# A change to a kernel

A Trainium2 kernel in Tile. Each change is traced through the code before it is run; then its result is given, and at the end why.

## The kernel

This version passes the check below. Parts that the changes do not touch are left out, as marked.

~~~python
from contextlib import ExitStack
import numpy as np
import concourse.bass as bass
import concourse.tile as tile
from concourse import mybir
from concourse.masks import make_identity
F32 = mybir.dt.float32
AF = mybir.ActivationFunctionType
ALU = mybir.AluOpType
AX = mybir.AxisListType
PSUM = bass.MemoryType.PSUM
DRAM = bass.MemoryType.DRAM
B, H, W, C = 4, 56, 56, 128
TOK = H * W
P = 2 * W
NT = TOK // P
GT = 4
NG = NT // GT
GW = GT * P
NH, HD = 4, 32
# ... lines 21 to 28 left out
HALF = TOK // 2
NE = 8
EC, HID, KT = 64, 512, 8
# ... lines 32 to 34 left out
LOTS = (2, 3)
# ... lines 36 to 39 left out
AHEAD = 3
# ... lines 41 to 43 left out
class Env:
# ... lines 45 to 92 left out
    def normalise(self, out, b, t, mv, rs):
        self.nc.vector.tensor_scalar(
            out, self.x[b][:, t, :], mv[:, t, 0:1], rs[:, t : t + 1], ALU.subtract, ALU.mult
        )
    def transposed(self, psum, xn):
        ps = psum.tile([128, 512], F32, tag="one", name="xT_ps")
# ... lines 99 to 101 left out
def neighbourhood_of_any_scores(env: Env):
    for b in range(1, B):
        env.fetch(b)
    with ExitStack() as ctx:
# ... lines 106 to 109 left out
        sp = ctx.enter_context(tc.tile_pool(name="a_small", bufs=2))
        wp = ctx.enter_context(tc.tile_pool(name="a_work", bufs=3))
        ps2 = ctx.enter_context(tc.tile_pool(name="a_ps2", bufs=2, space=PSUM))
        ps1 = ctx.enter_context(tc.tile_pool(name="a_ps1", bufs=4, space=PSUM))
# ... lines 114 to 156 left out
        for b in range(B):
            x = env.x[b]
            mv, rs = env.stats(sp, b)
            for g in range(NG):
                xn = wp.tile([P, GT, C], F32, tag="xn", name="xn")
                for j in range(GT):
                    env.normalise(xn[:, j, :], b, g * GT + j, mv, rs)
                ps = env.transposed(ps1, xn)
# ... lines 165 to 179 left out
                q_ps = ps1.tile([128, 512], F32, tag="one", name="q_ps")
# ... lines 181 to 186 left out
                k_ps = ps1.tile([128, 512], F32, tag="one", name="k_ps")
# ... lines 188 to 196 left out
            for u0 in range(0, WP // 2, 4):
                n = min(4, WP // 2 - u0)
                v_ps = ps1.tile([128, 4, C], F32, tag="one", name="v_ps")
# ... lines 200 to 208 left out
            def scores(t, pair, total):
                s_ps = ps2.tile([P, 2, 512], F32, tag="two", name="s_ps")
                for j in range(2):
                    n = 2 * pair + j
# ... lines 213 to 221 left out
                nc.vector.tensor_tensor(
                    s, s_ps[:, :, :KW], bias[:, 2 * pair : 2 * pair + 2, :], ALU.add
# ... lines 224 to 227 left out
                for j in range(2):
                    n = 2 * pair + j
# ... lines 230 to 237 left out
            def values(t, pair, e, o_ps):
                for j in range(2):
                    n = 2 * pair + j
                    eT_ps = ps1.tile([KC, 4, P], F32, tag="one", name="eT_ps")
# ... lines 242 to 265 left out
            def projected(t, o):
                oT_ps = ps1.tile([128, 512], F32, tag="one", name="oT_ps")
# ... lines 268 to 272 left out
                y_ps = ps1.tile([128, 512], F32, tag="one", name="y_ps")
# ... lines 274 to 276 left out
            steps = [(t, pair) for t in range(NT) for pair in range(2)]
            for i in range(len(steps) + 1):
                if i < len(steps):
                    t, pair = steps[i]
                    if pair == 0:
                        totals[t] = sp.tile([P, NH], F32, tag="total", name="total", bufs=3)
                    ahead[i] = scores(t, pair, totals[t])
                if i == 0:
                    continue
                t, pair = steps[i - 1]
                if pair == 0:
                    o_ps = ps1.tile([128, 512], F32, tag="one", name="o_ps")
                values(t, pair, ahead.pop(i - 1), o_ps)
                if pair == 0 and done is not None:
                    projected(*done)
                if pair == 1:
# ... lines 293 to 295 left out
            for g in range(NG):
                tiles = slice(g * GT, (g + 1) * GT)
                xn = wp.tile([P, GT, C], F32, tag="xn", name="xn")
                for j in range(GT):
                    env.normalise(xn[:, j, :], b, g * GT + j, mv, rs)
# ... lines 301 to 306 left out
                ps = env.transposed(ps1, xn)
# ... lines 308 to 310 left out
                for k in range(4):
                    h_ps = ps1.tile([128, 512], F32, tag="one", name="h_ps")
# ... lines 313 to 316 left out
                f_ps = ps1.tile([P, GT, C], F32, tag="one", name="f_ps")
# ... lines 318 to 327 left out
def head_norms(env, psum, pool, w, b_q, b_k, heads):
    nc = env.nc
    sq = pool.tile([128, 2 * C], F32, tag="sq", name="sq")
    nc.vector.tensor_tensor(sq, w[:, 0 : 2 * C], w[:, 0 : 2 * C], ALU.mult)
    part = pool.tile([128, 2 * NH], F32, tag="part", name="part")
    nc.vector.tensor_reduce(part, sq.rearrange("p (n d) -> p n d", d=HD), AX.X, ALU.add)
# ... lines 334 to 336 left out
    n_ps = psum.tile([128, 512], F32, tag="one", name="n_ps")
    nc.tensor.matmul(n_ps[:1, 0 : 2 * NH], env.ones[:, 0:1], part, start=True, stop=True)
# ... lines 339 to 343 left out
def neighbourhood_of_safe_scores(env: Env, f, first, others):
    with ExitStack() as ctx:
# ... lines 346 to 348 left out
        sp = ctx.enter_context(tc.tile_pool(name="n_small", bufs=3))
        wp = ctx.enter_context(tc.tile_pool(name="n_work", bufs=2))
        ps1 = ctx.enter_context(tc.tile_pool(name="n_ps1", bufs=2, space=PSUM))
# ... lines 352 to 373 left out
        for i in range(3):
            q = cp.tile([128, 8, WP], F32, tag=f"q{i}", name=f"q{i}")
            nc.gpsimd.memset(q, 0.0)
            q_pads.append(q)
        stripes = [(b, s) for b in range(B) for s in range(NG)]
# ... lines 379 to 381 left out
        held = [{} for _ in range(n)]
        statistics = [{} for _ in range(B)]
# ... lines 384 to 396 left out
        def ahead(i):
# ... lines 398 to 405 left out
            elif s == NG - 1:
                rs, off = roots(all_of["mv"], NT)
                for s2 in range(NG):
                    of = slice(s2 * GT, (s2 + 1) * GT)
                    held[b * NG + s2]["norm"] = rs[:, of], off[:, of]
# ... lines 411 to 423 left out
        def tokens(i):
            ps = env.transposed(ps1, held[i]["xn"])
            nc.scalar.copy(
                by_rows(xnT_all, i), ps.rearrange("p (r j c) -> p r j c", r=8, c=8)
            )
        def keys(i):
            k_ps = ps1.tile([128, 512], F32, tag="one", name="k_ps")
# ... lines 431 to 439 left out
        def queries(i):
            q_ps = ps1.tile([128, 512], F32, tag="one", name="q_ps")
# ... lines 442 to 450 left out
        def values(i):
            k0, k1, n = key_rows(i)
            held[i]["v"] = v = wp.tile([KB, NB, C], F32, tag="v", name="v", bufs=1)
            for j0 in range(0, NB, 4):
                m = min(4, NB - j0)
                v_ps = ps1.tile([KB, 4, C], F32, tag="one", name="v_ps")
# ... lines 457 to 494 left out
        def start_sums(i):
            s = stripes[i][1]
            for name, pad in (("d", pad_w), ("o", pad_v)):
                ps = pso.tile([128, 8, 64], F32, tag=name, name=f"{name}_ps")
                held[i][name] = ps
                if s in (0, NG - 1):
# ... lines 501 to 505 left out
                for side, c0 in enumerate((0, W - 3)):
                    nc.tensor.matmul(
                        ps[:, :, c0 : c0 + 3], pad, beside[:, side, :],
                        start=(side == 0), stop=False, skip_group_check=True,
                    )
        def add_blocks(i, half):
# ... lines 512 to 516 left out
            for j in range(j0, j1):
                c0, c1 = max(0, 8 * j - 3), min(W, 8 * j + 11)
                at = c0 - (8 * j - 3)
                for h in range(NH):
                    ch = slice(HD * h, HD * (h + 1))
                    nc.tensor.matmul(
                        o_ps[ch, :, c0:c1], v[:n, j, ch], e[:, h, j - j0, :, at : at + c1 - c0],
                        start=False, stop=(j == NB - 1), skip_group_check=True,
                    )
                for h in range(NH):
                    ch = slice(HD * h, HD * (h + 1))
                    nc.tensor.matmul(
                        d_ps[ch, :, c0:c1], env.ones[:n, 0:HD],
                        e[:, h, j - j0, :, at : at + c1 - c0],
# ... lines 531 to 536 left out
        def project(i):
            oT = held[i].pop("oT")
            held[i]["y"] = y_ps = ps1.tile([P, GT, C], F32, tag="one", name="y_ps")
# ... lines 540 to 557 left out
        def mlp_tokens(i):
            held[i]["zT"] = zT = wp.tile([128, GW], F32, tag="zT", name="zT", bufs=1)
            nc.scalar.copy(zT, env.transposed(ps1, held[i]["xn"]))
# ... lines 561 to 572 left out
        def mlp_out(i):
            h = held[i]["h"]
            held[i]["f"] = f_ps = ps1.tile([P, GT, C], F32, tag="one", name="f_ps")
# ... lines 576 to 588 left out
        def constants():
# ... lines 590 to 596 left out
        def late_constants():
            b_ps = ps1.tile([128, 512], F32, tag="one", name="b_ps")
            for k in range(4):
                nc.tensor.matmul(
                    b_ps[:, k : k + 1], w_fc1[:, k * 128 : (k + 1) * 128], ln2_b,
                    start=True, stop=True,
                )
            v_ps = ps1.tile([128, 512], F32, tag="one", name="bv_ps")
            nc.tensor.transpose(v_ps[:, :P], b_v, env.ident[:P, :P])
            b_vT = sp.tile([128, 1], F32, tag="b_vT", name="b_vT", bufs=1)
            nc.vector.tensor_copy(b_vT, v_ps[:, 0:1])
            nc.vector.tensor_tensor(b_fc1, b_fc1, b_ps[:, 0:4], ALU.add)
            nc.vector.tensor_scalar(w_fc1, w_fc1, ln2_w, None, ALU.mult)
# ... lines 610 to 625 stand in the diff
            nc.scalar.activation(one, env.ones[:, 0:1], func)
        with tc.manual_schedule(
            engines={mybir.EngineType.PE, mybir.EngineType.DVE, mybir.EngineType.Activation}
        ):
            ahead(0)
            xns = [normalised(0, held[0]["norm"])]
            ahead(1)
            xns.append(normalised(1, held[1]["norm"]))
            for i in range(2):
                held[i]["xn"] = xns[i]
                tokens(i)
                if i == 0:
                    constants()
# ... lines 639 to 642 left out
            for i in range(-1, n + 2):
                new, now, past, older = i + 1 < n, 0 <= i < n, 0 <= i - 1 < n, 0 <= i - 2
                more = i + 3 < n
                late = i > NG + 1
                if past:
                    held[i - 1]["xn"] = normalised(i - 1, held[i - 1]["norm"])
                if more:
# ... lines 650 to 654 left out
                fill(late, "some")
# ... lines 656 to 665 left out
                if more:
                    tokens(i + 3)
                if new:
                    weights(i + 1, 1)
                if more:
# ... lines 671 to 677 left out
                if i < 0:
                    late_constants()
                if past:
                    table(AF.Gelu)
                    mlp_hidden(i - 1)
                if now:
                    second_norm(i)
                if new:
                    start_sums(i + 1)
                    add_blocks(i + 1, 0)
                for _ in range(3):
                    if pending < n and pending <= i + NG + 4:
# ... lines 690 to 695 stand in the diff
    v = pool.tile([p, n], F32, tag="v_eps", name="v_eps")
    nc.vector.tensor_scalar(v, var, 1e-5, None, ALU.add)
    r = pool.tile([p, n], mybir.dt.int32, tag="guess", name="guess")
    nc.vector.tensor_scalar(r, v.bitcast(mybir.dt.int32), 1, None, ALU.logical_shift_right)
    nc.vector.tensor_tensor(r, env.magic[:p, :n], r, ALU.subtract)
    y = r.bitcast(F32)
    t = pool.tile([p, n], F32, tag="newton", name="newton")
    for i in range(3):
        nc.vector.tensor_tensor(t, y, y, ALU.mult)
        nc.vector.scalar_tensor_tensor(t, t, -0.5, v, ALU.mult, ALU.mult)
        out = y if into is None or i < 2 else into
        nc.vector.scalar_tensor_tensor(out, t, 1.5, y, ALU.add, ALU.mult)
    return out
class Flow:
    def __init__(self, env, ctx, inner=None):
        tc = env.tc
        self.psum = ctx.enter_context(tc.tile_pool(name="f_ps", bufs=3, space=PSUM))
        self.ps_scores = ctx.enter_context(tc.tile_pool(name="f_ps_s", bufs=3, space=PSUM))
        self.ps_sums = ctx.enter_context(tc.tile_pool(name="f_ps_o", bufs=2, space=PSUM))
        self.const = (inner or ctx).enter_context(tc.tile_pool(name="f_const", bufs=1))
        self.small = (inner or ctx).enter_context(tc.tile_pool(name="f_small", bufs=2))
        self.work = (inner or ctx).enter_context(tc.tile_pool(name="f_work", bufs=2))
    def one(self, shape, name):
        return self.psum.tile(shape, F32, tag="one", name=name)
def norms(env, small, b):
    nc = env.nc
    out = {}
    def group(g):
        if g == 0:
            out["st"] = small.tile([P, NT, 6], F32, tag="ln_st", name="ln_st")
            out["mv"] = small.tile([P, NT, 2], F32, tag="ln_mv", name="ln_mv")
        for t in range(g * GT, (g + 1) * GT):
            nc.vector.bn_stats(out["st"][:, t, :], env.x[b][:, t, :])
            nc.vector.bn_aggr(out["mv"][:, t, :], out["st"][:, t, :])
    def root():
        mv = out["mv"]
        out["rs"] = rs = inverse_root(env, small, mv[:, :, 1])
# ... lines 733 to 742 stand in the diff
        self.env, self.is_late = env, late
        nc = env.nc
        cp = ctx.enter_context(env.tc.tile_pool(name="s_const", bufs=1, side="right"))
        self.gates_w = cp.tile([128, 3, C], F32, tag="gates_w", name="gates_w")
        self.gates_b = cp.tile([128, 4, 2], F32, tag="gates_b", name="gates_b")
        self.late = cp.tile([128, 1], F32, tag="late", name="late")
        self.group = cp.tile([128, C], F32, tag="group", name="group")
        self.tiny = cp.tile([128, 1], F32, tag="tiny", name="tiny")
        nc.gpsimd.memset(self.tiny, 1e-8)
        self.fa = cp.tile([128, 3, HALF], F32, tag="fa", name="fa")
        self.fb = cp.tile([128, 2, HALF], F32, tag="fb", name="fb")
        self.fa2 = self.fa[:, 2, :]
        self.taps = cp.tile([WAVES, 2, 2, C2], F32, tag="taps", name="taps")
# ... lines 756 to 762 stand in the diff
        nc.sync.dma_start(self.gates_b, ins["gates_b"])
        nc.sync.dma_start(self.group, ins["groups"])
        nc.sync.dma_start(self.late, ins["L0_conv_b_fc2"].unsqueeze(1))
        def constants():
            nc.vector.tensor_scalar(
                self.gates_b[:, 0, :], self.gates_b[:, 0, :], 2.0, None, ALU.add
            )
            nc.vector.tensor_scalar(self.group, self.group, 1.0 / (TOK * GC), None, ALU.mult)
            nc.vector.tensor_scalar(
                self.taps[64:WAVES, :, 1, :], self.taps[64:WAVES, :, 1, :], -1.0, None, ALU.mult
            )
            if not self.is_late:
                nc.vector.memset(self.late, 0.0)
# ... lines 776 to 778 left out
        def products(c0):
            cols = slice(c0, c0 + n)
            nc.sync.dma_start(
                waves, ins["waves"].rearrange("w (k t) -> w k t", k=2)[:, :, cols]
            )
            for i, out in enumerate((self.fa[:, 0:2], self.fb)):
                f_ps = psum.tile([128, 2, n], F32, tag="one", name="f_ps")
                for j in range(2):
                    for k, side in enumerate(self.SIDES):
                        nc.tensor.matmul(
                            f_ps[side, j, :], self.taps[:, i, j, :], waves[:, k, :],
                            start=True, stop=True,
                        )
                nc.scalar.copy(out[:, :, cols], f_ps)
            nc.scalar.activation(self.fa2[:, cols], self.fa[:, 0, cols], AF.Square)
            nc.scalar.activation(mag, self.fa[:, 1, cols], AF.Square)
        def squared(c0):
            fa2 = self.fa2[:, c0 : c0 + n]
            nc.vector.tensor_tensor(fa2, fa2, mag, ALU.add)
        def magnitudes(c0):
            fa2 = self.fa2[:, c0 : c0 + n]
            nc.scalar.activation(mag, fa2, AF.Sqrt, bias=self.tiny)
            nc.scalar.activation(gain, mag, AF.Sigmoid)
        def scaled(c0):
            fa, fa2 = self.fa[:, 0:2, c0 : c0 + n], self.fa2[:, c0 : c0 + n]
            nc.vector.tensor_scalar(mag, mag, 1e-8, None, ALU.add)
            nc.vector.reciprocal(mag, mag)
            nc.vector.scalar_tensor_tensor(gain, gain, 0.95, mag, ALU.mult, ALU.mult)
            nc.vector.tensor_tensor(
                fa, fa, gain.unsqueeze(1).to_broadcast([128, 2, n]), ALU.mult
# ... lines 809 to 820 stand in the diff
        def over_group(sums):
            ps = psum.tile([128, 512], F32, tag="one", name="g_ps")
            n = sums.shape[1]
            nc.tensor.matmul(ps[:, :n], self.group, sums, start=True, stop=True)
            out = sp.tile([128, 1], F32, tag="mean", name="mean", bufs=4)
            nc.vector.tensor_reduce(out, ps[:, :n], AX.X, ALU.add)
            return out
        def tokens(g):
            if g == 0:
                held["sums"] = sp.tile([128, NG], F32, tag="sums", name="sums")
            nc.scalar.activation(
                xT[:, g * GW : (g + 1) * GW],
                env.transposed(psum, x[:, g * GT : (g + 1) * GT, :]),
                AF.Identity,
                bias=self.late,
                accum_out=held["sums"][:, g : g + 1],
            )
        def mean():
            held["mean"] = over_group(held["sums"])
            held["minus"] = sp.tile([128, 1], F32, tag="minus", name="minus")
            nc.vector.tensor_scalar(held["minus"], held["mean"], -1.0, None, ALU.mult)
            held["squares"] = sp.tile([128, NG], F32, tag="squares", name="squares")
        def squares(g):
            scratch = self.parts[:, 0:2, :].rearrange("p r n -> p (r n)")
            nc.scalar.activation(
                scratch, xT[:, g * GW : (g + 1) * GW], AF.Square,
                bias=held["minus"], accum_out=held["squares"][:, g : g + 1],
            )
        def root():
            held["root"] = inverse_root(env, sp, over_group(held["squares"]))
        def normalise(k):
            part = xT[:, k * HALF // 2 : (k + 1) * HALF // 2]
            nc.vector.tensor_scalar(
                part, part, held["mean"], held["root"], ALU.subtract, ALU.mult
            )
        def unit(t0):
            n = UT * P
            cols = slice(t0 * P, t0 * P + n)
            places = {
                "forget": (0, 2), "h": (2, 4), "let_in": (4, 6), "delta": (6, 8), "td": (4, 8),
                "e": (8, 10), "sq": (8, 10), "one_e": (10, 12), "xs": (16, 18), "ab": (10, 12),
                "p1": (12, 14), "p2": (14, 16), "gd": (12, 16), "pq": (16, 18),
                "d2": (18, 19), "t2": (19, 20), "sq2": (20, 21), "kk": (18, 19), "rest": (19, 20),
# ... lines 864 to 867 left out
            def products(a, c):
                nc.vector.tensor_tensor(v["p1"], twice(a[:, 0]), c, ALU.mult)
                nc.vector.tensor_tensor(v["p2"], twice(a[:, 1]), c, ALU.mult)
            def complex_sum(out):
                p1, p2 = v["p1"], v["p2"]
                nc.vector.tensor_tensor(out[:, 0], p1[:, 0], p2[:, 1], ALU.subtract)
                nc.vector.tensor_tensor(out[:, 1], p1[:, 1], p2[:, 0], ALU.add)
            def gate(i, out, func):
                g_ps = psum.tile([128, 2, n], F32, tag="one", name="g_ps")
                for r in range(2):
                    for k, side in enumerate(sides):
                        at = k * HALF + t0 * P
# ... lines 880 to 885 left out
                        out[:, r], g_ps[:, r], func, bias=self.gates_b[:, i, r : r + 1]
                    )
            def delta():
                gate(2, v["delta"], AF.Identity)
                e = v["e"]
                nc.scalar.activation(e, v["delta"], AF.Abs)
                nc.scalar.activation(e, e, AF.Exp, scale=-1.0)
                nc.scalar.activation(v["one_e"], e, AF.Identity, bias=env.ones[:, 0:1])
            def turned():
                for r, part in enumerate(sides):
                    for k, side in enumerate(sides):
                        at = k * HALF + t0 * P
                        nc.scalar.copy(v["xs"][side, r, :], xT[part, at : at + n])
# ... lines 899 to 905 stand in the diff
                nc.vector.tensor_tensor(e, e, one_e, ALU.add)
            def source_gate():
                h, e = v["h"], v["e"]
                nc.vector.scalar_tensor_tensor(e, e, 0.1, v["let_in"], ALU.mult, ALU.mult)
                nc.vector.tensor_tensor(h, h, e, ALU.mult)
            def parts(*at):
                i, j = at
                return self.parts[:, i : j + 1 : j - i, :]
            def traces():
                td, forget = v["td"], v["forget"]
                nc.vector.tensor_tensor(td[:, 0], forget[:, 0], forget[:, 1], ALU.add)
                nc.vector.tensor_tensor(td[:, 1], forget[:, 0], forget[:, 1], ALU.mult)
                nc.vector.tensor_tensor(td[:, 0:2], td[:, 0:2], self.fa[:, 0::2, cols], ALU.mult)
            def fourths():
                td, t2, ab = v["td"], v["t2"], v["ab"]
                at = places["sq"][0], places["d2"][0]
                nc.vector.tensor_tensor(parts(*at), td[:, 0:2], td[:, 0:2], ALU.mult)
                nc.vector.scalar_tensor_tensor(
                    t2[:, 0], td[:, 1], -2.0, v["sq"][:, 0], ALU.mult, ALU.add
# ... lines 925 to 927 left out
            def fourths_trace():
# ... lines 929 to 935 left out
                nc.vector.tensor_tensor(v["sq"][:, 1], td[:, 2], td[:, 2], ALU.mult)
            def sums():
                td, sq, gd = v["td"], v["sq"], v["gd"]
                ts, ds = td[:, 0::2], td[:, 1::2]
                nc.vector.scalar_tensor_tensor(gd[:, 1::2], ts, 1.0, ds, ALU.add, ALU.mult)
                nc.vector.tensor_tensor(sq, sq, ds, ALU.subtract)
                nc.vector.scalar_tensor_tensor(gd[:, 0::2], sq, 1.0, ts, ALU.add, ALU.add)
            def sums_of_fourths():
# ... lines 944 to 949 left out
                nc.vector.scalar_tensor_tensor(
                    v["rest"][:, 0], gd[:, 1], -1.0, ab[:, 0], ALU.add, ALU.mult
                )
            def product_of_sums():
# ... lines 954 to 958 left out
            def pair():
                td, pq, rest = v["td"], v["pq"], v["rest"]
                nc.vector.tensor_tensor(rest[:, 0], td[:, 0], rest[:, 0], ALU.subtract)
                nc.vector.tensor_tensor(pq[:, 0], pq[:, 0], rest[:, 0], ALU.add)
# ... lines 963 to 966 left out
            def result():
                h, mh, pq = v["h"], v["sq"], v["pq"]
                nc.vector.tensor_tensor(mh, mh, v["forget"], ALU.mult)
                nc.vector.tensor_tensor(mh, mh, twice(pq[:, 0]), ALU.mult)
            def result_sum():
                h, mh, pq = v["h"], v["sq"], v["pq"]
# ... lines 973 to 979 left out
            def turned_back():
                back["y"] = y_ps = psum.tile([P, UT, 2, C], F32, tag="one", name="y_ps")
                for r in range(2):
                    for t in range(UT):
                        nc.tensor.transpose(
                            y_ps[:, t, r, :], v["h"][:, r, t * P : (t + 1) * P], env.ident
                        )
            def added():
                for r in range(2):
                    into = x.rearrange("p (k t) c -> p k t c", k=2)[:, :, t0 : t0 + UT, sides[r]]
                    nc.vector.tensor_tensor(
                        into,
                        into,
                        back["y"][:, :, r, :].rearrange("p t (k c) -> p k t c", k=2),
# ... lines 994 to 1028 stand in the diff
    def __init__(self, env, ctx, flow):
        self.env, self.flow = env, flow
        nc, ins = env.nc, env.ins
        cp = ctx.enter_context(env.tc.tile_pool(name="m_const", bufs=1, side="right"))
        self.big = ctx.enter_context(env.tc.tile_pool(name="m_big", bufs=1, side="right"))
        self.small = ctx.enter_context(env.tc.tile_pool(name="m_small", bufs=1, side="right"))
        self.experts = env.load(cp, "experts", ins["L2_ffn_expert_w"].rearrange("e d c -> d e c"))
        self.expert_b = env.load(cp, "expert_b", ins["L2_ffn_expert_b"])
        self.router = env.load(cp, "router", ins["L2_ffn_router_w"])
        self.router_b = env.row(cp, "router_b", ins["L2_ffn_router_b"])
        self.early = cp.tile([P, NE], F32, tag="early", name="early")
        for i in range(NE):
            nc.gpsimd.memset(self.early[:, i : i + 1], float(NE - i))
    def pieces(self, b):
# ... lines 1043 to 1049 left out
        def likeliest(p):
# ... lines 1051 to 1054 left out
            nc.vector.tensor_tensor(
                at, at, self.early.unsqueeze(1).to_broadcast(full), ALU.mult
            )
            first = sp.tile([P, NT], F32, tag="first", name="first")
            nc.vector.tensor_reduce(first, at, AX.X, ALU.max)
            nc.vector.tensor_tensor(at, at, over_experts(first), ALU.is_equal)
            return at
        def tokens(g):
            if g == 0:
                held["xnT"] = self.big.tile([128, TOK], F32, tag="xnT", name="xnT")
            xn = flow.work.tile([P, GT, C], F32, tag="xn", name="xn")
            for j in range(GT):
                t = g * GT + j
                nc.vector.tensor_scalar(
                    xn[:, j, :], x[:, t, :], norm["mv"][:, t, 0:1], norm["rs"][:, t : t + 1],
                    ALU.subtract, ALU.mult,
                )
            nc.vector.tensor_copy(
                held["xnT"][:, g * GW : (g + 1) * GW], env.transposed(flow.psum, xn)
            )
# ... lines 1075 to 1095 left out
        def top():
            p = held["p"]
            held["top"] = first = likeliest(p)
            rest = sp.tile(full, F32, tag="rest", name="rest")
            nc.vector.scalar_tensor_tensor(rest, first, -2.0, p, ALU.mult, ALU.add)
            held["rest"] = rest
        def gates():
            p, first = held["p"], held["top"]
            second = likeliest(held["rest"])
            held["gate"] = gate = sp.tile(full, F32, tag="gate", name="gate")
            nc.vector.tensor_tensor(gate, first, second, ALU.add)
# ... lines 1107 to 1142 left out
        out = take + [lambda g=g: tokens(g) for g in range(NG)] + [logits, top, gates]
        for g in range(NG):
            out.append(lambda g=g: biases(g))
            for t in range(g * GT, (g + 1) * GT):
                for e0 in range(0, NE, 4):
                    out.append(lambda t=t, e0=e0: some(t, e0))
        return out
class Attention:
    def __init__(self, env, ctx, flow, soft):
# ... lines 1152 to 1157 left out
        cp, ps = flow.const, flow.psum
        self.w_out = {}
        if soft is not None:
# ... lines 1161 to 1163 left out
    def kernel_weights(self):
        env, cp, ps, held = self.env, self.flow.const, self.flow.psum, {}
# ... lines 1166 to 1181 left out
    def prepare(self, kind, b, norm, g):
# ... lines 1183 to 1190 left out
        env.evacuate(self.xnT[:, g * GW : (g + 1) * GW], env.transposed(flow.psum, xn))
# ... lines 1192 to 1196 left out
        for k in tiles:
            parts.setdefault(key_tile(k)[1], []).append(k)
# ... lines 1199 to 1272 left out
    def run(self, mains, first, background, trail):
        nc, flow = self.env.nc, self.flow
        steps = [(i, g, k) for i in range(len(mains)) for g in range(NG) for k in range(NK)]
        z, ahead, sums, done = {}, [], None, None
        norm, following = first, None
        def begin(i, g):
            z[i, g] = self.queries(mains[i][0], g)
        for g in range(NG):
            self.prepare(*mains[0], norm, g)
            if g == 0:
                begin(0, 0)
        early = AHEAD + 6
        for at in range(-AHEAD, len(steps)):
            if 0 < at + early < len(steps) and steps[at + early][2] == 0:
                begin(*steps[at + early][:2])
            if at + AHEAD < len(steps):
                i, g, k = steps[at + AHEAD]
                ahead.append(self.weights(*mains[i], z[i, g], k))
# ... lines 1291 to 1294 left out
            if (g, k) == (0, 0):
                pieces, following, after = background(i)
                count, spent = len(pieces), 0
                tails = trail(i)
            if k == 0:
                sums = flow.ps_sums.tile([128, 512], F32, tag="o", name="o_ps")
            n = key_tile(k)[1]
            nc.tensor.matmul(
                sums[:, :GW], self.keep[:n, k, :], ahead.pop(0), start=(k == 0), stop=(k == NK - 1)
            )
            if k == 2 and done is not None:
                self.finish(*done)
            if tails is not None and g > 0 and k in TRAIL:
                tails[g - 1][TRAIL.index(k)]()
            if k == NK - 1:
                done = kind, b, g, sums
            while spent < count and spent < count * (g * NK + k + 1) // ((NG - 1) * NK):
                pieces[spent]()
                spent += 1
            if (g, k) == (NG - 2, NK - 1):
                after()
            if g == NG - 1 and i + 1 < len(mains):
                for g2 in range(NG):
# ... lines 1318 to 1320 left out
        if tails is not None:
            run_all(tails[NG - 1])
# ... lines 1323 to 1325 left out
def centred(env, pool, name, src):
    t = env.load(pool, name, src)
    mean = pool.tile([src.shape[0], 1], F32, tag="row_mean", name="row_mean")
    env.nc.vector.tensor_reduce(mean, t, AX.X, ALU.add)
    env.nc.vector.tensor_scalar(mean, mean, 1.0 / C, None, ALU.mult)
    env.nc.vector.tensor_scalar(t, t, mean, None, ALU.subtract)
    return t
def product(env, pool, psum, name, a, c, scale=1.0):
    ps = psum.tile([128, 512], F32, tag="one", name="w_ps")
# ... lines 1335 to 1339 left out
def value_weights(env, pool, psum, w, bias=None):
    nc = env.nc
    w_v = centred(env, pool, "w_v", w)
    ps = psum.tile([128, 512], F32, tag="one", name="w_ps")
# ... lines 1344 to 1346 left out
    if bias is None:
# ... lines 1348 to 1352 left out
class ExpertChoice:
    def __init__(self, env, ctx, flow):
# ... lines 1355 to 1375 left out
        self.small = ctx.enter_context(env.tc.tile_pool(name="e_small", bufs=2, side="right"))
# ... lines 1377 to 1381 left out
    def pieces(self, b):
# ... lines 1383 to 1388 left out
        def tokens(g):
            if g == 0:
                for name, n in (("st", 6), ("mv", 2)):
                    held[name] = sp.tile([P, NT, n], F32, tag=f"ln_{name}", name=f"ln_{name}")
                held["rs"] = sp.tile([P, NT], F32, tag="c_rs", name="c_rs")
                held["best"] = sp.tile([2 * EC, NG * KT], F32, tag="best", name="best")
            st, mv, rs = held["st"], held["mv"], held["rs"]
            tiles = slice(g * GT, (g + 1) * GT)
            for t in range(g * GT, (g + 1) * GT):
                nc.vector.bn_stats(st[:, t, :], x[:, t, :])
                nc.vector.bn_aggr(mv[:, t, :], st[:, t, :])
            nc.vector.tensor_copy(rs[:, tiles], inverse_root(env, sp, mv[:, tiles, 1]))
            held["xn"] = xn = self.work.tile([P, GT, C], F32, tag="xn", name="xn")
            for j in range(GT):
                t = g * GT + j
                nc.vector.tensor_scalar(
                    xn[:, j, :], x[:, t, :], mv[:, t, 0:1], rs[:, t : t + 1],
                    ALU.subtract, ALU.mult,
                )
        def turned(g):
            held["zT"] = zT = self.work.tile([128, GW], F32, tag="zT", name="zT")
            nc.vector.tensor_copy(zT, env.transposed(flow.psum, held["xn"]))
# ... lines 1411 to 1457 left out
        def pooled():
            p = held["pooled"]
            mean = sp.tile([2 * EC, 1], F32, tag="c_mean", name="c_mean")[rows]
            nc.vector.tensor_reduce(mean, p, AX.X, ALU.add)
            nc.vector.tensor_scalar(mean, mean, 1.0 / C, None, ALU.mult)
            nc.vector.tensor_scalar(p, p, mean, inverse, ALU.subtract, ALU.mult)
# ... lines 1464 to 1468 left out
        groups = [
            [lambda g=g: tokens(g), lambda g=g: turned(g), lambda g=g: logits(g)]
            for g in range(NG)
        ]
        rest = [choose]
        for g in range(NG):
            rest += [lambda g=g: weighed(g), lambda g=g: pool(g), lambda g=g: gather(g)]
        return groups, rest + [pooled]
    def experts(self, ctx, pools):
        env, nc, flow = self.env, self.env.nc, self.flow
        self.late = ctx.enter_context(env.tc.tile_pool(name="e_late", bufs=2))
        self.outs = [
            self.late.tile([2 * EC, C], F32, tag=f"out{i}", name=f"out{i}", bufs=1) for i in range(2)
# ... lines 1482 to 1485 left out
        def first(q):
            h_ps = flow.one([128, 512], "h_ps")
            for i in range(ET):
                at = (ET * q + i) * B
                nc.tensor.matmul(
                    h_ps[32 * i : 32 * (i + 1), :], self.pooledT[:, at : at + 32],
                    self.lots[q][:, 0, i, :], start=True, stop=True,
                )
            h[q] = self.late.tile([128, HID], F32, tag="c_h", name="c_h")
            nc.scalar.copy(h[q], h_ps)
        def turned(q):
# ... lines 1497 to 1499 left out
            g[q] = self.late.tile([128, HC, ET, 32], F32, tag="c_g", name="c_g")
# ... lines 1501 to 1508 left out
        def second(q):
# ... lines 1510 to 1517 left out
            found = self.late.tile([128, C], F32, tag="found", name="found")
# ... lines 1519 to 1523 left out
        for q in range(NQ + 2):
            if q < NQ:
                first(q)
            if 0 < q <= NQ:
                turned(q - 1)
# ... lines 1529 to 1533 left out
    def scatter(self):
        env, nc, flow = self.env, self.env.nc, self.flow
        for pair in range(2):
            out = self.outs[pair]
            bias = self.late.tile([2 * EC, C], F32, tag="c_bias", name="c_bias")
            nc.vector.tensor_scalar(bias, self.bias2, self.inverse[pair], None, ALU.mult)
            nc.vector.scalar_tensor_tensor(
                out, out, self.inverse[pair], bias, ALU.mult, ALU.add
            )
            for g in range(NG):
# ... lines 1544 to 1548 left out
                for j in range(GT):
                    t = g * GT + j
                    for half in range(2):
                        rows = slice(half * EC, (half + 1) * EC)
                        nc.tensor.matmul(
                            ys[half][:, j, :], self.taken[pair][rows, t * P : (t + 1) * P],
                            out[rows], start=True, stop=True,
                        )
                for half in range(2):
                    b = 2 * pair + half
# ... lines 1559 to 1563 left out
def neighbour_tables(rpb):
# ... lines 1565 to 1577 left out
    return {
        "rpb_bands": bands.reshape(2, KB, NH, 8, QC),
        "rpb_heads": np.repeat(rpb.T, HD, axis=1),
        "outside": out.reshape(K7 * K7, NG, GW)[:, [0, NG - 1]].astype(np.float32),
# ... lines 1582 to 1596 left out
def normalised_transposed(env, xnT, b, small, work, psum, keep=None):
    mv, rs = env.stats(small, b)
    for g in range(NG):
        tiles = slice(g * GT, (g + 1) * GT)
        xn = work.tile([P, GT, C], F32, tag="xn", name="xn") if keep is None else keep[:, tiles, :]
        for j in range(GT):
            env.normalise(xn[:, j, :], b, g * GT + j, mv, rs)
        env.evacuate(xnT[:, g * GW : (g + 1) * GW], env.transposed(psum, xn))
def transposed_weights(env, pool, psum, name, src):
    t = env.load(pool, f"{name}_rows", src)
    ps = psum.tile([128, 512], F32, tag="one", name="w_ps")
# ... lines 1608 to 1611 left out
def softmax_of_any_scores(env: Env):
    with ExitStack() as ctx:
# ... lines 1614 to 1616 left out
        sp = ctx.enter_context(tc.tile_pool(name="g_small", bufs=2))
        wp = ctx.enter_context(tc.tile_pool(name="g_work", bufs=2))
        ps1 = ctx.enter_context(tc.tile_pool(name="g_ps1", bufs=6, space=PSUM))
        pso = ctx.enter_context(tc.tile_pool(name="g_pso", bufs=2, space=PSUM))
        w_q = transposed_weights(env, cp, ps1, "w_q", ins["L2_attn_Wq"])
        w_k = transposed_weights(env, cp, ps1, "w_k", ins["L2_attn_Wk"])
        w_v = transposed_weights(env, cp, ps1, "w_v", ins["L2_attn_Wv"])
# ... lines 1624 to 1627 left out
        for b in range(B):
            x = env.x[b]
            xnT = bp.tile([128, TOK], F32, tag="xnT", name="xnT")
            normalised_transposed(env, xnT, b, sp, wp, ps1)
# ... lines 1632 to 1634 left out
            for g in range(NG):
                cols = slice(g * GW, (g + 1) * GW)
                q_ps = ps1.tile([128, 512], F32, tag="one", name="q_ps")
                nc.tensor.matmul(q_ps[:, :GW], w_q, xnT[:, cols], start=True, stop=True)
                nc.scalar.activation(qT[:, cols], q_ps[:, :GW], AF.Identity, bias=b_q)
                k_ps = ps1.tile([128, 512], F32, tag="one", name="k_ps")
                nc.tensor.matmul(k_ps[:, :GW], w_k, xnT[:, cols], start=True, stop=True)
                nc.scalar.activation(kT[:, cols], k_ps[:, :GW], AF.Identity, bias=b_k)
                v_ps = ps1.tile([P, GT, C], F32, tag="one", name="v_ps")
# ... lines 1644 to 1654 left out
            def scores(t):
                s = wp.tile([P, NG, GW], F32, tag="s", name="s")
                most = sp.tile([P, NG], F32, tag="most", name="most")
                for g in range(NG):
                    s_ps = ps1.tile([128, 512], F32, tag="one", name="s_ps")
# ... lines 1660 to 1681 left out
            def values(t, e, inverse):
                o_ps = pso.tile([P, C], F32, tag="o", name="o_ps")
                for g in range(NG):
                    eT_ps = ps1.tile([P, GT, P], F32, tag="one", name="eT_ps")
# ... lines 1686 to 1703 left out
def laid_out(inputs):
# ... lines 1705 to 1719 left out
    a.update(neighbour_tables(a["L0_conv_rpb"]))
# ... lines 1721 to 1733 left out
def folded_weights(env: Env, ctx):
# ... lines 1735 to 1747 left out
    with (
        tc.tile_pool(name="w_setup", bufs=1) as up,
        tc.tile_pool(name="w_ps", bufs=2, space=PSUM) as ps,
    ):
# ... lines 1752 to 1785 left out
        env.fetch(0, NG)
        nc.vector.tensor_tensor(rpb, rpb, rpb, ALU.mult)
        nc.vector.tensor_reduce(norms2[:, 4 * NH : 5 * NH], rpb, AX.X, ALU.add)
        sq = up.tile([128, C], F32, tag="sq2", name="sq2")
        part = up.tile([128, 2], F32, tag="part2", name="part2")
        nc.vector.tensor_tensor(sq, z_w, z_w, ALU.mult)
        nc.vector.tensor_reduce(part[:, 0:1], sq, AX.X, ALU.add)
        nc.vector.tensor_tensor(part[:, 1:2], z_b, z_b, ALU.mult)
        n_ps = ps.tile([128, 512], F32, tag="one", name="n_ps")
        nc.tensor.matmul(n_ps[:1, :2], env.ones[:, 0:1], part, start=True, stop=True)
# ... lines 1796 to 1806 left out
        last = bound[:, NH:]
        nc.vector.scalar_tensor_tensor(
            last, norms2[:, 5 * NH : 5 * NH + 1], C**0.5, norms2[:, 5 * NH + 1 :],
            ALU.mult, ALU.add,
        )
        nc.vector.tensor_scalar(last, last, C**0.5, None, ALU.mult)
        most = up.tile([1, 1], F32, tag="most", name="most")
        nc.vector.tensor_reduce(most, bound, AX.X, ALU.max)
        nc.vector.tensor_scalar(most, most, SAFE, None, ALU.is_le)
        nc.vector.tensor_copy(safe, most)
    return f, soft, nc.values_load(safe, min_val=0, max_val=1)
def run_all(pieces):
    for piece in pieces:
        piece()
def layers_of_safe_scores(env: Env, f, soft):
    with ExitStack() as ctx:
        tc = env.tc
# ... lines 1824 to 1833 stand in the diff
        attention = Attention(env, inner, flow, soft)
        def both(pieces, b):
            more, out = norms(env, flow.small, b)
            return pieces + more, out
        mains = [(kind, b) for kind in "sk" for b in range(B)]
        held = {}
        def background(i):
            if i < B - 1:
                pieces = recurrence.pieces(i + 1, flow.psum)
                if i == 0:
                    pieces = pieces + attention.kernel_weights()
                pieces, out = both(pieces, i + 1)
                return pieces, out, (to_mixture if i == B - 2 else lambda: None)
            b = i - (B - 1)
            pieces, out = [], None
            if b < B:
                pieces = held["mixture"].pieces(b)
            if b > 1:
                groups, rest = held["choice"].pieces(b - 2)
                pieces = pieces + sum(groups, []) + rest
            if b < B:
                pieces, out = both(pieces, b)
            return pieces, out, (to_weights if b == B - 1 else lambda: None)
# ... lines 1857 to 1860 left out
        def to_weights():
            mixing.close()
            held["lots"] = right.enter_context(
                tc.tile_pool(name="e_lots", bufs=LOTS[0], side="right")
            )
            held["choice"].weights(held["lots"], range(LOTS[0]))
        def trail(i):
            if i < len(mains) - 1:
                return None
            groups, held["rest"] = held["choice"].pieces(B - 1)
            return groups
        attention.run(mains, first["out"], background, trail)
        inner.close()
        choice = held["choice"]
        more = right.enter_context(tc.tile_pool(name="e_more", bufs=LOTS[1], side="right"))
        choice.weights(more, range(LOTS[0], LOTS[0] + LOTS[1]))
        run_all(held["rest"])
        choice.experts(ctx, [(held["lots"], LOTS[0]), (more, LOTS[1])])
        choice.scatter()
        right.close()
def layers_of_any_scores(env: Env):
    neighbourhood_of_any_scores(env)
    with ExitStack() as ctx:
        recurrence = Recurrence(env, ctx, False)
        psum = ctx.enter_context(env.tc.tile_pool(name="s_ps", bufs=4, space=PSUM))
        run_all(recurrence.transforms(psum))
        for b in range(B):
            run_all(recurrence.pieces(b, psum))
    softmax_of_any_scores(env)
    with ExitStack() as ctx:
        with ExitStack() as inner:
            flow = Flow(env, ctx, inner)
            attention = Attention(env, inner, flow, None)
            run_all(attention.kernel_weights())
            mixture = Mixture(env, inner, flow)
            for b in range(B):
                run_all(mixture.pieces(b))
            pieces, first = norms(env, flow.small, 0)
            run_all(pieces)
            attention.run(
                [("k", b) for b in range(B)],
                first,
# ... lines 1903 to 1908 left out
        for b in range(B):
            groups, rest = choice.pieces(b)
            run_all(sum(groups, []) + rest)
# ... lines 1912 to 1935 left out
~~~

## The check

Each version is built for the chip and then run in the instruction-level simulator with its race detector on. The run must end, and the outputs must be finite and agree with the reference within bounds. A version can fail by a data race, a semaphore race, a deadlock, NaN or inf, wrong values, a read of memory that it has not written, or a refusal by the build. The simulator fills memory that was never written with NaN and refuses most reads of bytes that still belong to an earlier tile. Tile gives a tile its slot at its first write; tiles of one tag take their slots in the order in which the code first writes them, while other ready work may be reordered; a deadlock over slots is found when the kernel is built.

## Change 1, to the kernel above

~~~diff
--- before.py
+++ after.py
@@ -610,16 +610,21 @@
             p_ps = ps1.tile([128, 512], F32, tag="one", name="bp_ps")
             nc.tensor.matmul(p_ps[:1, :C], b_vT, w_proj, start=True, stop=True)
             nc.vector.tensor_tensor(b_proj, b_proj, p_ps[:1, :C], ALU.add)
-        queues = [[first(ps1), NG + 3, 0, 0], [others(ps1), n - NG - 2, 0, 0]]
+        alone, long = set(), set()
+        queues = [
+            [first(ps1, alone, long), NG + 3, 0, 0], [others(ps1, alone, long), n - NG - 2, 0, 0]
+        ]
         def fill(late, part):
             queue = queues[late]
             pieces, places, at, spent = queue
             due = min(len(pieces), len(pieces) * (at + 1) // places)
             if part == "some":
                 due = min(due, spent + 2)
-            while spent < due and (part == "all" or getattr(pieces[spent], "alone", False)):
+            while spent < due and (part == "all" or pieces[spent] in alone):
                 pieces[spent]()
                 spent += 1
+                if pieces[spent - 1] in long:
+                    break
             queue[2:] = at + (part == "all"), spent
         def table(func):
             one = sp.tile([128, 1], F32, tag="one", name="one", bufs=1)
@@ -690,6 +695,8 @@
                         ahead(pending)
                         pending += 1
                 fill(late, "all")
+            for pieces, _, _, spent in queues:
+                run_all(pieces[spent:])
 def inverse_root(env, pool, var, into=None):
     nc = env.nc
     p, n = var.shape
@@ -733,10 +740,7 @@
         out["off"] = off = small.tile([P, NT], F32, tag="ln_off", name="ln_off")
         nc.vector.scalar_tensor_tensor(off, mv[:, :, 0], -1.0, rs, ALU.mult, ALU.mult)
         nc.vector.tensor_scalar(off, off, 1.0, None, ALU.add)
-    return [alone(lambda g=g: group(g)) for g in range(NG)] + [root], out
-def alone(piece):
-    piece.alone = True
-    return piece
+    return [lambda g=g: group(g) for g in range(NG)] + [root], out
 class Recurrence:
     SIDES = [slice(i * C2, (i + 1) * C2) for i in range(2)]
     def __init__(self, env, ctx, late):
@@ -756,7 +760,7 @@
         self.xT = cp.tile([128, TOK], F32, tag="xT", name="xT")
         self.parts = cp.tile([128, 21, UT * P], F32, tag="parts", name="parts")
         self.small = ctx.enter_context(env.tc.tile_pool(name="s_small", bufs=2, side="right"))
-    def transforms(self, psum):
+    def transforms(self, psum, alone=set(), long=set()):
         nc, ins, n = self.env.nc, self.env.ins, HALF // 8
         nc.sync.dma_start(self.taps, ins["taps"])
         nc.sync.dma_start(self.gates_w, ins["gates_w"])
@@ -809,12 +813,16 @@
             )
             nc.vector.tensor_tensor(gain, gain, gain, ALU.mult)
             nc.vector.tensor_tensor(fa2, fa2, gain, ALU.mult)
-        return [constants] + [
-            lambda c0=c0, step=step: step(c0)
-            for c0 in range(0, HALF, n)
-            for step in (products, squared, magnitudes, scaled)
-        ]
-    def pieces(self, b, psum):
+        out = [constants]
+        for c0 in range(0, HALF, n):
+            for step in (products, squared, magnitudes, scaled):
+                out.append(lambda c0=c0, step=step: step(c0))
+                if step in (squared, scaled):
+                    alone.add(out[-1])
+                if step is magnitudes:
+                    long.add(out[-1])
+        return out
+    def pieces(self, b, psum, alone=set(), long=set()):
         env, nc, sides = self.env, self.env.nc, self.SIDES
         sp, x, xT = self.small, env.x[b], self.xT
         held = {}
@@ -899,7 +907,8 @@
             def softplus():
                 e, one_e = v["e"], v["one_e"]
                 nc.vector.scalar_tensor_tensor(e, one_e, -1.0, e, ALU.add, ALU.subtract)
-                nc.scalar.activation(one_e, one_e, AF.Ln)
+            def logarithm():
+                nc.scalar.activation(v["one_e"], v["one_e"], AF.Ln)
             def softplus_sum():
                 e, one_e, d = v["e"], v["one_e"], v["delta"]
                 nc.vector.scalar_tensor_tensor(e, d, 0.0, e, ALU.max, ALU.subtract)
@@ -994,35 +1003,35 @@
                         ALU.add,
                     )
             fa, fb = self.fa[:, 0:2, cols], self.fb[:, :, cols]
-            on_vector = [
-                alone(piece) for piece in (
-                    source_gate, traces, fourths, fourths_trace, sums, sums_of_fourths,
-                    product_of_sums, pair,
-                    lambda: products(fa, v["h"]),
-                    lambda: (complex_sum(v["sq"]), result()),
-                    result_sum,
-                )
-            ]
             gates = [
                 delta,
                 lambda: gate(0, v["forget"], AF.Sigmoid),
                 lambda: gate(1, v["let_in"], AF.Sigmoid),
+                turned,
             ]
-            middle = [
-                turned,
-                alone(lambda: products(fb, v["xs"])),
-                softplus,
-                alone(lambda: complex_sum(v["h"])),
-                alone(softplus_sum),
+            early = [lambda: products(fb, v["xs"]), softplus]
+            late = [
+                softplus_sum, source_gate, traces, fourths, fourths_trace, sums, sums_of_fourths,
+                product_of_sums, pair,
+                lambda: products(fa, v["h"]),
+                lambda: (complex_sum(v["sq"]), result()),
+                result_sum,
             ]
-            return gates, middle + on_vector, [turned_back, alone(added)]
-        out = [lambda g=g: tokens(g) for g in range(NG)] + [mean]
-        out += [lambda g=g: squares(g) for g in range(NG)] + [root]
-        out += [alone(lambda k=k: normalise(k)) for k in range(4)]
+            source = lambda: complex_sum(v["h"])
+            end = [turned_back, added]
+            long.add(turned)
+            alone.update(early + [source, added] + late)
+            return gates + early, [source, logarithm] + late, end
+        out = [lambda g=g: tokens(g) for g in range(NG)]
+        long.add(out[-1])
+        out += [mean] + [lambda g=g: squares(g) for g in range(NG)]
+        long.add(out[-1])
+        out += [root] + [lambda k=k: normalise(k) for k in range(4)]
+        alone.update(out[-4:])
         last = []
         for t0 in range(0, NT // 2, UT):
-            gates, middle, end = unit(t0)
-            out += gates + last + middle
+            begin, rest, end = unit(t0)
+            out += begin + last + rest
             last = end
         return out + last
 class Mixture:
@@ -1824,10 +1833,11 @@
         right, mixing = ExitStack(), ExitStack()
         recurrence = Recurrence(env, right, True)
         first = {}
-        def others(psum):
+        def others(psum, alone, long):
             more, out = norms(env, recurrence.small, 0)
             first.update(out=out)
-            return recurrence.pieces(0, psum) + more
+            alone.update(more)
+            return recurrence.pieces(0, psum, alone, long) + more
         neighbourhood_of_safe_scores(env, f, recurrence.transforms, others)
         inner = ctx.enter_context(ExitStack())
         flow = Flow(env, ctx, inner)
~~~

### Trace

1. Diff in order.
 - Queues and `fill`: sets `alone`, `long`; a `break` after a piece in `long`.
 - End of the safe neighbourhood loop: `run_all(pieces[spent:])` for both queues.
 - `norms` loses the `alone(...)` marking, and the function `alone` is deleted.
 - `transforms`: same piece order, now with marks. `squared` and `scaled` are alone, `magnitudes` is long.
 - `softplus` loses its `Ln`, which becomes `logarithm`.
 - `unit`: `turned`, `products(fb, xs)` and `softplus` move ahead of the previous unit's `turned_back`, `added`. `self.parts` rows are touched; no pool tag or shape changes.
 - `pieces`: the last `tokens` and last `squares` are long, `normalise` is alone.
 - `others` takes the sets and marks all of `more`.

2. Names. `first(ps1, alone, long)` is `recurrence.transforms`, whose signature takes three arguments. `others(psum, alone, long)` matches its call. Other callers, `recurrence.pieces(i + 1, flow.psum)`, `recurrence.pieces(b, psum)` and `recurrence.transforms(psum)`, use the default sets, which are only added to there. The members are functions, so `in alone` works by identity. In `transforms`, the `out` of `products` is local to that nested function and does not disturb the new list. Whether an unseen line still calls the deleted `alone` cannot be seen from the printed code.

3. Do the reordered rows in `self.parts` collide? The new unit's `begin` writes delta (6,8), forget (0,2), let_in (4,6), e (8,10), one_e (10,12), xs (16,18), p1 (12,14) and p2 (14,16). The previous unit still owes `turned_back`, which reads only `v["h"]`, rows (2,4), and `added`, which reads PSUM and writes x. Rows (2,4) are next written by `source`, which is `complex_sum(v["h"])`, placed after `last`. p1 and p2 survive from `early` to `source`, because nothing in `last` writes rows 12 to 16. The old pq (16,18) is last used in `result_sum`, earlier in the list. `turned` reads xT, which `added` does not touch. The move is clean.

4. The split `Ln`: `softplus` reads `one_e` as 1+exp, then `logarithm` overwrites it, then `softplus_sum` reads it through `nc.vector.tensor_tensor(e, e, one_e, ALU.add)`. `source` between them touches p1, p2 and h. The order of values is as before.

5. Constants: TOK = 3136, P = 112, NT = 28, NG = 7, HALF = 1568, n in `transforms` = 196, so there are 8 values of c0. Queue 0 has 1 + 8·4 = 33 pieces. Index 0 is `constants`; for c0 number m the indices are 1+4m products, 2+4m squared, 3+4m magnitudes, 4+4m scaled. Long pieces are 3, 7, ..., 31. Places = NG + 3 = 10. `late = i > NG + 1` means i > 8, so queue 0 is served for i = -1 to 8, which is exactly 10 "all" calls, with `due = 33*(at+1)//10`: 3, 6, 9, 13, 16, 19, 23, 26, 29, 33.

6. Suspicion: with a break after every `magnitudes`, does queue 0 still finish by its tenth call? By hand, starting at spent = 0:
 - at 0: "some" stops, since `constants` is not alone. "all" runs 0, 1, 2; spent 3.
 - at 1, due 6: piece 3 is long, break; spent 4.
 - at 2, due 9: "some" runs 4; "all" runs 5, 6, 7, break; spent 8.
 - at 3: 8, then 9, 10, 11, break; spent 12.
 - at 4: 12, then 13, 14, 15, break; spent 16.
 - at 5, due 19: 16, then 17, 18; spent 19.
 - at 6, due 23: 19 is long, break; spent 20.
 - at 7, due 26: 20, then 21, 22, 23, break; spent 24.
 - at 8, due 29: 24, then 25, 26, 27, break; spent 28.
 - at 9, due 33: 28, then 29, 30, 31, break; spent 32.

 Piece 32, `scaled(1372)`, is left. Further "some" calls in left-out lines would not help: at the last trip spent is 28, "some" can pass only 28, and 29 is `products`, which is not alone. The final "all" is printed as the last line of the loop body, so nothing of queue 0 follows it while `late` is False.

7. When does piece 32 run? From i = 9 on, `fill(late, ...)` picks `queues[1]`. Piece 32 runs only in the new `for pieces, _, _, spent in queues: run_all(pieces[spent:])`, after i = 29.

8. Does queue 1 need its result sooner? UT: `squares` writes rows 0:2 of parts as GW = 448 columns, so UT·P = 224 and UT = 2; there are 7 units, the last with t0 = 12 and columns 1344 to 1567. Queue 1 holds 20 pieces of tokens, mean, squares, root and normalise, then 7·22 = 154, then 8 from `more`: 182. Places = 28 - 7 - 2 = 19, and i = 9 to 29 gives 21 calls. Early trips: at 0 due 9, break at piece 6, spent 7; at 1 due 19, break at piece 14, spent 15; at 2 due 28, break at `turned` (23), spent 24; at 3 due 38, reached. Turned pieces are 20 or 22 apart, against about 9.6 due per call, so the queue catches up. The last unit begins at 150: `turned` 153, `source` 158, `traces` 162, `products(fa, h)` 167. At at = 16 the break leaves spent 154; at at = 17 due is 172, so 162 and 167 run in that call (i = 26). Later calls, at = 18 to 20, empty the queue.

9. So for batch 0 `traces` reads `self.fa[:, 0::2, cols]`, and `products(fa, ...)` reads `self.fa[:, 0:2, cols]`, in columns 1372 to 1567, before `scaled(1372)` has multiplied `fa` by gain and `fa2` by gain². Those bytes are written: `products(1372)` filled `fa`, and `squared(1372)` filled `fa2` with the squared magnitude. They are finite, not NaN, and hold unnormalised coefficients where 0.95·sigmoid(mag)/mag scaling should have been applied. The write comes later in program order, so Tile orders it as a write after those reads. That gives neither a race nor an unwritten read, only the wrong version of the data.

10. The late `scaled(1372)` also depends on `mag` and `gain`, whose allocation is in the left-out lines 776-778. If they share `self.parts`, batches 1 to 3 would get bad factors too; this is not visible and is not needed.

11. Other failures met earlier? The tail `scaled` is VectorE work on SBUF with no PSUM slot. No added semaphore or tile exists, so no slot cycle is apparent. The wrong filter enters sums, fourths and products with no division in the printed lines, so overflow to inf is possible but less likely than a finite error. The affected positions are the last 196 of each half for batch 0, which then pass through both later layers.

12. Weighing: the reordered unit and the `Ln` split hold. The break starves queue 0 by exactly one piece on every schedule, and batch 0's last unit uses unscaled `fa` and `fa2`. The expected outcome is finite outputs outside the bounds. The remaining doubt is whether the error falls within tolerance, or grows to inf.

Verdict before the run: it gives wrong values (chance of passing: 6 in 100).

### Result

The version produced NaN or inf.

~~~text
NonfiniteError: parts_224 has 3 nonfinite elements, 0.010463169642857142%
~~~

## Trying a fix

Steps 6, 7 and 9 found the fault. The 3 nonfinite elements are 0.010463% of 28672 = 128 · 224, one row of `parts`. A repair must finish queue 0 at its last place, so the `break` must not act there.

~~~diff
--- before.py
+++ after.py
@@ -624,5 +624,5 @@
                 pieces[spent]()
                 spent += 1
-                if pieces[spent - 1] in long:
+                if pieces[spent - 1] in long and at + 1 < places:
                     break
             queue[2:] = at + (part == "all"), spent
~~~

At `at` = 9 queue 0 now runs pieces 28 to 32, so `scaled(1372)` precedes every piece of queue 1. Queue 1 passes its last long piece, 153, before `at` = 18, so its order stays. No tile or slot is added, and the extra piece is VectorE work. The remaining risk is a second source of nonfinite values in left-out lines of the unit, which is small since the reordered rows were found clean. Chance of passing: 88 in 100.

The patched version passed the check.

The pass confirms that finishing queue 0 before queue 1 starts is enough. It does not show which instruction first gave a nonfinite value, nor in which batch. The lines that allocate `mag` and `gain` (776 to 778) are left out, so two paths stay open: an overflow in batch 0 from the unscaled coefficients, or, if those buffers share `self.parts`, bad factors from the late `scaled(1372)` in a later batch (step 10). Both come from the same late piece, and the patch removes both. The patched version was not run on a chip. The patch cures the fault and gives up the stop after piece 31. "the `break` must not act there" is too strong: running the rest of queue 0 after its "all" call at i = 8 would also mend it.

## Why change 1 failed

Tile orders accesses as the program writes them, so a producer left for the `run_all` after the loop cannot serve a reader issued inside it. Before the change `fill` had no break, and the tenth call, whose due is the full 33, finished queue 0 before queue 1 was served.

The wrong program order comes from the code, so a chip would also use the unscaled coefficients (not run).

The trace in hindsight. Steps 6 to 9 found the cause; step 11 misjudged its symptom, and step 12 and the verdict repeat it: "overflow to inf is possible but less likely than a finite error". It looked for a division and did not follow the powers. In `scaled`, `nc.vector.scalar_tensor_tensor(gain, gain, 0.95, mag, ALU.mult, ALU.mult)` holds the coefficient's magnitude to at most about 0.95, since `gain` is a sigmoid. Without it `fa2` is a raw squared magnitude. `traces` multiplies it into `td`, `fourths` has `td[:, 0:2], td[:, 0:2], ALU.mult`, and `fourths_trace` squares again. Unbounded inputs can overflow such a chain, so nonfinite values deserved more weight, though the input sizes are not printed.

A count in step 8 is also off: `products(fa, h)` is piece 169, not 167, since it stands tenth in `late` and `softplus_sum` is 160. With due 172 at i = 26 the conclusion stands.

To carry over. When a paced work queue gains an early break, recount whether its last producer still runs before the next queue consumes its data. If the skipped step bounds a magnitude, follow the later squarings before forecasting a finite error.
